# A change to a kernel

A Trainium2 kernel in raw Bass. Each change is traced through the code before it is run; then its result is given, and at the end why.

## The kernel

This version passes the check below. Parts that the changes do not touch are left out, as marked.

~~~python
from contextlib import ExitStack
import concourse.bass as bass
from concourse import mybir
ALU = mybir.AluOpType
ACT = mybir.ActivationFunctionType
AX_X = mybir.AxisListType.X
F32 = mybir.dt.float32
F32R = mybir.dt.float32r
F16 = mybir.dt.float16
P = 128
HEAD = 64
MIN_TILES = 5
EPS = 1e-5
MASKED = -1e30
DMA = 16
PARTS_OUT = 8
def wait(eng, sem, value):
    if isinstance(value, int) and value <= 0:
        return
    eng.wait_ge(sem, value)
# ... lines 21 to 28 left out
def split_lo_dve(nc, lo, src, hi, scale=None):
    if scale is None:
        return nc.vector.tensor_tensor(lo, src, f32(hi), ALU.subtract)
    return nc.vector.scalar_tensor_tensor(out=lo, in0=src, scalar=scale, in1=f32(hi),
                                          op0=ALU.mult, op1=ALU.subtract)
def three_pass(pe, out, pairs, skip=False):
# ... lines 35 to 39 left out
def layer_kernel(nc, x, ctx_t, wq, wk, wv, wo, bo, sq, sk, sv, so, router, w_gate, w_up, w_down, out):
    NTOK, D = x.shape
    TILES = NTOK // P
    DC = D // P
    _, C, TJ = ctx_t.shape
    J = TJ // 2
# ... lines 46 to 48 left out
    GROUPS = TILES // 2
    STEPS = TILES * PAIRS
    EXPERTS, _, F = w_gate.shape
    FC = F // P
    HALF = 512
    SCALE = HEAD ** -0.5
    assert REM == HEAD and DC == 2 and PAIRS == 8 and HALF == 2 * J and E == 2 * HALF
    with ExitStack() as root:
        def sem(name):
            return root.enter_context(nc.semaphore(name))
        def sbuf(stack, name, shape, dt=F32):
            return stack.enter_context(nc.sbuf_tensor(name, shape, dt))
        def psum(stack, name, shape=(P, HALF)):
            return stack.enter_context(nc.psum_tensor(name, list(shape), F32))
        ident = sbuf(root, "ident", [P, P])
        neg_half = sbuf(root, "neg_half", [P, 2])
        zero = sbuf(root, "zero", [P, 1])
        class Weights:
# ... lines 67 to 73 left out
            def split_hi(self, act, n):
                dmas, stage, hi, lo = self.jobs[n]
                act.wait_ge(self.loaded[n], DMA * len(dmas))
                split_hi_act(nc, hi, stage).then_inc(self.his, 1)
            def split_lo(self, dve, n):
                dmas, stage, hi, lo = self.jobs[n]
                dve.wait_ge(self.his, n + 1)
                split_lo_dve(nc, lo, stage, hi).then_inc(self.los, 1)
            def wait_split(self, eng, jobs):
                eng.wait_ge(self.los, jobs)
        def plain_jobs(w, hi, lo, stages):
            w = w.rearrange("(c p) n -> p c n", p=P)
            half = w.shape[1] // 2
# ... lines 87 to 90 left out
        def ln_buffers(stack, phase, rows, own=True):
            return dict(
                rows=rows,
# ... lines 94 to 102 left out
        def ln_stats(dve, ln, g):
            wait(dve, ln["s_xn"], 2 * g)
            for u in range(2):
                nc.vector.bn_stats(ln["stats"][:, u, :], ln["rows"](g, u)).then_inc(ln["s_stats"], 1)
# ... lines 107 to 112 left out
            nc.vector.tensor_scalar(ln["veps"][:], ln["mv"][:, :, 1], EPS, None, ALU.add).then_inc(ln["s_veps"], 1)
# ... lines 114 to 120 left out
                nc.vector.tensor_scalar(dst, ln["rows"](g, u), ln["mv"][:, u, 0:1],
                                        ln["rstd"][:, u:u + 1], ALU.subtract, ALU.mult).then_inc(ln["s_xn"], 1)
        MAX_TILES = 2 * TILES + 1 + (EXPERTS - 2) * MIN_TILES
        ROW = D + EXPERTS + 1
        CAP = NTOK + P
        acc = nc.dram_tensor("acc", (NTOK + P, D), F32, kind="Internal").ap()
        xs_dram = nc.dram_tensor("xs", (EXPERTS * CAP + MAX_TILES * P, ROW), F32, kind="Internal").ap()
# ... lines 128 to 137 left out
        def make_consts(pool):
            nc.gpsimd.memset(ident[:], 0.0).then_inc(s_const, 1)
            nc.gpsimd.memset(neg_half[:], -0.5).then_inc(s_const, 1)
            nc.gpsimd.memset(zero[:], 0.0).then_inc(s_const, 1)
            pool.wait_ge(s_const, 3)
            nc.gpsimd.affine_select(out=ident[:], in_=ident[:], compare_op=ALU.not_equal, fill=1.0, base=0,
                                    pattern=[[-1, P]], channel_multiplier=1).then_inc(s_const, 1)
            pool.wait_ge(s_const, CONSTS)
        with ExitStack() as ph:
            SLOTS = 3
# ... lines 148 to 197 left out
            s_raw = [sem(f"x_ctx_loaded{i}") for i in range(2)]
# ... lines 199 to 230 left out
            def absorption(t, u, p, first, look, drain, late):
# ... lines 232 to 236 left out
                if u == 0 and not drain and late and p < PAIRS - 1:
# ... lines 238 to 248 left out
            def _(sp):
                def load(t, u):
                    wait(sp, s_ctx, 3 * (t - 1))
                    wait(sp, s_rem, t - 1)
                    sp.dma_start(ctx_raw[:, u, 0, :], ctx_t[t, 0:P, :]).then_inc(s_raw[u], DMA)
                    sp.dma_start(ctx_raw[0:REM, u, 1, :], ctx_t[t, P:C, :]).then_inc(s_raw[u], DMA)
                    sp.dma_start(ctx_raw[REM:P, u, 1, :], ctx_t[t, P:C, :]).then_inc(s_raw[u], DMA)
                def load_x(g):
                    wait(sp, s_kept, DMA * (g - SLOTS + 1))
                    sp.dma_start(x_ring[:, g % SLOTS, :, :], x_dram[:, bass.ds(2 * g, 2), :]).then_inc(s_more, DMA)
                def keep_x(g):
                    sp.wait_ge(bo_added, 2 * g + 2)
                    sp.dma_start(x_mid_rows[:, bass.ds(2 * g, 2), :], x_ring[:, g % SLOTS, :, :]).then_inc(s_kept, DMA)
                sp.dma_start(x_ring[:, 0], x_dram[:, 0:2, :]).then_inc(s_x, DMA)
                sp.dma_start(wk_stage[0], wk[0:P, :].rearrange("p (k j) -> p k j", k=2)).then_inc(s_wk, DMA)
                for rows in (slice(0, REM), slice(REM, P)):
                    sp.dma_start(wk_stage[1][rows], wk[P:C, :].rearrange("p (k j) -> p k j", k=2)).then_inc(s_wk, DMA)
# ... lines 266 to 276 left out
                sp.dma_start(blank_dram, pt_sb[:, 4, 0:ROW]).then_inc(s_blank, DMA)
# ... lines 278 to 283 left out
                sp.dma_start(acc[NTOK:NTOK + P, :], blank_dram[:, 0:D]).then_inc(s_fill, DMA)
# ... lines 285 to 293 left out
                sp.wait_ge(s_kept, DMA * GROUPS)
            @block.gpsimd
            def _(pool):
                make_consts(pool)
                nc.gpsimd.memset(pt_sb[:, 4, 0:ROW - 1], 0.0).then_inc(s_blank_row, 1)
                nc.gpsimd.iota(pt_sb[:, 4, ROW - 1:ROW], pattern=[[0, 1]], base=NTOK, channel_multiplier=1,
                               allow_small_or_imprecise_dtypes=True).then_inc(s_blank_row, 1)
                def split_part(t, u, part):
                    raw = ctx_raw[:, u]
                    if part == 0:
                        pool.wait_ge(s_raw[u], 3 * DMA * (t // 2 + 1))
                        wait(pool, v_mm, PAIRS * (t - 1))
                        wait(pool, s_mm, PAIRS * (t - 1))
                        round_pool(nc, cx_hi[:, u, :], raw[:, 0, :], zero).then_inc(s_ctx, 1)
                    if part == 1:
                        round_pool(nc, cr_hi[:, u, :], raw[:, 1, :], zero).then_inc(s_ctx, 1)
# ... lines 310 to 313 left out
                def tile(t, u, first, last, look, drain=False):
                    for p in range(PAIRS):
# ... lines 316 to 328 left out
                        if p == 6 and not first:
# ... lines 330 to 332 left out
                            row = x_ring[:, (t - 1) // 2 % SLOTS, 1 - u, :]
                            nc.gpsimd.tensor_tensor(row, row, bo_b[:], ALU.add).then_inc(bo_added, 1)
# ... lines 335 to 351 left out
            def _(pe):
# ... lines 353 to 375 left out
                def values(n, u, p):
                    jt, half = p % 4, p // 4
                    wait(pe, v_done, n)
                    rows = slice(jt * P, (jt + 1) * P)
                    c = slice(half * HALF, (half + 1) * HALF)
                    three_pass(pe, v_ps[:], hi_lo(cx_hi[:, u, rows], cx_lo[:, u, rows], wv_hi[:, c], wv_lo[:, c]) + [
                        (cr_hi[:, u, rows], wv_rem[:, c]), (cr_lo[:, u, rows], wv_rem[:, c])]).then_inc(v_mm, 1)
# ... lines 383 to 406 left out
                def tile(t, u, first, last, look, drain=False):
                    for p in range(PAIRS):
# ... lines 409 to 411 left out
                        early, late = [absorption(t, u, p, first, look, drain, k) for k in (False, True)]
# ... lines 413 to 498 left out
            def _(act):
# ... lines 500 to 522 left out
                def tile(t, u, first, last, look, drain=False):
                    for p in range(PAIRS):
# ... lines 525 to 527 left out
                        early, late = [absorption(t, u, p, first, look, drain, k) for k in (False, True)]
# ... lines 529 to 538 left out
                        if (not first if p < LAG_S else cur):
# ... lines 540 to 544 left out
                            for b in range(2):
                                ex = nc.scalar.activation(p_sb[:, k, b * J:(b + 1) * J], s_ps[1 - w][:, b * J:(b + 1) * J],
                                                          ACT.Exp, bias=nmax[:, k, b:b + 1], scale=1.0,
                                                          accum_out=rsum[:, k, b:b + 1])
                            ex.then_inc(exp_done, 1)
# ... lines 550 to 573 left out
            def _(dve):
# ... lines 575 to 581 left out
                def absorbed_lo(m, pair, h, two_banks, mid=False):
# ... lines 583 to 586 left out
                    split_lo_dve(nc, rest, four(bank[REM:P, 2 * P:4 * P]), rest).then_inc(qk_done, 1)
# ... lines 588 to 591 left out
                def wk_lo_copy(pair):
                    dve.wait_ge(wk_hi_done, pair + 1)
                    split_lo_dve(nc, wkt_part(wkt_lo, pair), wk_bank(pair)[:], wkt_part(wkt_hi, pair)).then_inc(wk_done, 1)
                def tile(t, u, first, last, look, drain=False):
                    for p in range(PAIRS):
# ... lines 597 to 599 left out
                        early, late = [absorption(t, u, p, first, look, drain, k) for k in (False, True)]
# ... lines 601 to 631 left out
                        if p % 4 == 3 and (not first if p < LAG_PV else cur):
                            dve.wait_ge(ot_hi_done, 2 * t + (1 if p >= LAG_PV else 0))
                            split_lo_dve(nc, ot_part(ot_lo, p), o_ps[:], ot_part(ot_hi, p)).then_inc(ot_done, 1)
                        if p == 5 and not first:
                            dve.wait_ge(y_mm, t)
                            row = x_ring[:, (t - 1) // 2 % SLOTS, 1 - u, :]
                            nc.vector.tensor_tensor(row, y_ps[:, 0:D], row, ALU.add).then_inc(y_added, 1)
# ... lines 639 to 649 left out
                def rem_lo(t, u):
                    dve.wait_ge(s_ctx, 3 * t + 2)
                    split_lo_dve(nc, cr_lo[:, u, :], ctx_raw[:, u, 1, :], cr_hi[:, u, :]).then_inc(s_rem, 1)
                def split_wv_rem():
                    dve.wait_ge(weights.his, V_SPLIT)
                    split_lo_dve(nc, wv_rem[REM:P, :], p_flat[REM:P, E:2 * E], wv_rem[REM:P, :]).then_inc(weights.los, 1)
# ... lines 656 to 667 left out
        x_sb = sbuf(root, "x_sb", [P, TILES, D])
        mask = sbuf(root, "mask", [P, 4, P])
# ... lines 670 to 672 left out
        s_acc_stored, s_scat = sem("f_acc_stored"), sem("f_rows_scattered")
        r_raw = sbuf(root, "r_raw", [P, DC, EXPERTS])
        s_router = sem("router_loaded")
        I32 = mybir.dt.int32
        first_tile = sbuf(root, "first_tile", [P, EXPERTS + 1], I32)
        last_tile = sbuf(root, "last_tile", [P, EXPERTS], I32)
        region = sbuf(root, "region_shift", [P, EXPERTS], I32)
        pairs = sbuf(root, "pairs", [P, 1], I32)
        last_pair = sbuf(root, "last_pair", [P, 1], I32)
        part_done = sbuf(root, "part_done", [P, PARTS_OUT], I32)
        raw = sbuf(root, "e_raw", [P, 3 * DC * F])
        s_raw = [sem(f"e_raw_loaded{i}") for i in range(3)]
        w_hi = sbuf(root, "e_w_hi", [P, 2, 3 * DC * F], F32R)
        w_lo = sbuf(root, "e_w_lo", [P, 2, 3 * DC * F], F32R)
# ... lines 687 to 692 stand in the diff
                eng.dma_start(raw[:, c * GU:(c + 1) * GU].rearrange("p (c f) -> p c f", c=DC),
                              (w_gate, w_up)[c][e].rearrange("(c p) f -> p c f", p=P)).then_inc(s_raw[c], DMA)
            else:
                eng.dma_start(raw[:, 2 * GU:].rearrange("p (c d) -> p c d", c=FC),
                              w_down[e].rearrange("(c p) d -> p c d", p=P)).then_inc(s_raw[c], DMA)
        with ExitStack() as ph:
            wq_hi, wq_lo = w_hi[:, 0, 0:DC * E], w_lo[:, 0, 0:DC * E]
            wk_hi, wk_lo = w_hi[:, 1, 0:DC * E], w_lo[:, 1, 0:DC * E]
            wv_hi, wv_lo = pair_of(ph, "sv", DC * E)
            wo_hi, wo_lo = pair_of(ph, "so", PAIRS * D)
            xt_hi, xt_lo = [a[:, 1, DC * E:DC * E + 4 * DC * P].rearrange("p (x d t) -> p x d t", x=2, d=DC) for a in (w_hi, w_lo)]
# ... lines 704 to 727 left out
            qk_ps = [psum(ph, f"sqk_ps{i}") for i in range(2)]
            v_ps = psum(ph, "sv_ps")
            s_ps = [psum(ph, f"ss_ps{i}") for i in range(2)]
            t_ps = psum(ph, "st_ps")
            o_ps = psum(ph, "so_ps")
            y_ps = psum(ph, "sy_ps")
            s_zero = sem("s_kbd_zeroed")
            qk_mm, qk_hi_done, qk_done = sem("s_qk_mm"), sem("s_qk_hi"), sem("s_qk_split")
            v_mm, v_done = sem("s_v_mm"), sem("s_v_copied")
            xt_mm, xt_hi_done, xt_done = sem("s_xt_mm"), sem("s_xt_hi"), sem("s_xt_split")
            s_mm, sm_done, max_done, exp_done = sem("s_s_mm"), sem("s_masked"), sem("s_max"), sem("s_exp")
            rinv_done, norm_done = sem("s_rinv"), sem("s_norm")
            t_mm, t_done = sem("s_t_mm"), sem("s_t_copied")
# ... lines 741 to 747 stand in the diff
            base = sbuf(ph, "r_base", [P, EXPERTS])
            hist = sbuf(ph, "r_hist", [P, GROUPS + 1])
            rank = sbuf(ph, "r_rank", [P, 4, EXPERTS])
            minus2 = sbuf(ph, "r_minus2", [P, 2, EXPERTS])
            minus1 = sbuf(ph, "r_minus1", [P, 2, 1])
# ... lines 753 to 762 left out
            gates = [sbuf(ph, f"r_gate{i}", [P, 2, 1]) for i in range(3)]
# ... lines 764 to 766 left out
            hs8, hs4, hs2, hs1 = [sbuf(ph, f"r_hs{w}", [P, 2, 2, w]) for w in (8, 4, 2, 1)]
            slot = sbuf(ph, "r_slot", [P, 2, 2, 1], mybir.dt.uint32)
            r_gate, r_gate2 = sbuf(ph, "r_dma_gate", [P, 1]), sbuf(ph, "r_copy_gate", [P, 1])
            late = {n: dict(
                zip(("lg", "e", "tq", "w2"), [sbuf(ph, f"late{n}_{i}", [P, n, EXPERTS]) for i in range(4)]),
# ... lines 772 to 778 stand in the diff
            upto = sbuf(ph, "tiles_upto", [P, EXPERTS + 1])
# ... lines 780 to 785 stand in the diff
            s_rp, pre_mm, s_place, s_base = sem("r_pool_ops"), sem("r_pre_mm"), sem("r_place_done"), sem("r_base_done")
            s_rgate, chain, s_lexp = sem("r_dma_gate_done"), sem("r_late_chain"), sem("r_late_exp")
# ... lines 788 to 794 stand in the diff
                for g in range(4):
                    group(g, g % 2, first=(g == 0), look=True, look2=True)
                with eng.Fori(2, GROUPS // 2 - 1) as i:
                    for x in range(2):
                        group(2 * i + x, x, first=False, look=True, look2=True)
                for x in range(2):
                    group(GROUPS - 2 + x, x, first=False, look=(x == 0))
                group(GROUPS, 0, first=False, look=False, drain=True)
            block = ph.enter_context(nc.Block())
            @block.sync
            def _(sp):
# ... lines 806 to 810 left out
                for c in range(3):
                    load_piece(sp, 0, c)
                for e in range(EXPERTS):
                    first = e * (TILES + 1)
                    sp.dma_start(xs_tiles[first:first + MIN_TILES],
                                 blank_dram.unsqueeze(0).to_broadcast([MIN_TILES, P, ROW])).then_inc(s_fill, DMA)
                acc_rows = acc[0:NTOK, :].rearrange("(t p) d -> p t d", p=P)
                with sp.Fori(0, GROUPS) as g:
                    sp.wait_ge(y_added, g + 1)
                    sp.dma_start(acc_rows[:, bass.ds(2 * g, 2), :], x_sb[:, bass.ds(2 * g, 2), :]).then_inc(s_acc_stored, DMA)
            @block.gpsimd
            def _(pool):
                nc.gpsimd.memset(f32(kbd_hi[:]), 0.0).then_inc(s_zero, 1)
                nc.gpsimd.memset(f32(kbd_lo[:]), 0.0).then_inc(s_zero, 1)
                G = nc.gpsimd
# ... lines 826 to 850 left out
                def slots_of(g):
# ... lines 852 to 856 left out
                    wait(pool, s_scat, 4 * DMA * g)
# ... lines 858 to 871 left out
                def dma_gate(i):
                    wait(pool, s_rgate, i)
                    nc.gpsimd.tensor_tensor(r_gate[:], zero[:], zero[:], ALU.add).then_inc(s_rgate, 1)
                def scatter(index, row):
                    nc.gpsimd.indirect_dma_start(
                        out=xs_dram, out_offset=bass.IndirectOffsetOnAxis(ap=index, axis=0), in_=row,
                        in_offset=None).then_inc(s_scat, DMA)
# ... lines 879 to 903 left out
                def group(g, x, first, look, look2=False, drain=False):
                    for p in range(PAIRS):
# ... lines 906 to 913 left out
                        if p == 7 and not first:
                            wait(pool, s_xf, 2 * g - 2)
                            ln_rstd(pool, ln_f, g - 1)
                            if not drain:
                                pool.wait_ge(ln_f["s_rstd"], g)
                                G.tensor_tensor(shift_f[:], ln_f["mv"][:, :, 0], ln_f["rstd"][:], ALU.mult).then_inc(s_shift, 1)
                                pool.wait_ge(s_shift, 2 * g - 1)
                                G.tensor_tensor(shift_f[:], zero[:].to_broadcast([P, 2]), shift_f[:], ALU.subtract).then_inc(s_shift, 1)
# ... lines 922 to 925 left out
                nc.gpsimd.affine_select(out=mask[:], in_=mask[:], compare_op=ALU.is_ge, fill=MASKED, base=0,
                                        pattern=[[0, 4], [-1, P]], channel_multiplier=1).then_inc(s_mask, 1)
# ... lines 928 to 932 left out
                for e in range(EXPERTS):
                    G.memset(rank[:, :, e:e + 1], float(EXPERTS - e)).then_inc(s_rc, 1)
                    G.memset(base0[:, e:e + 1], float(e * CAP)).then_inc(s_rc, 1)
                for a, v in ((minus2, -2.0), (minus1, -1.0), (c512, 512.0), (onesf, 1.0)) + tuple((a, 1.0) for a in run):
                    G.memset(a[:], v).then_inc(s_rc, 1)
                for s, t in ((0, -4), (1, -2), (2, 2 * GROUPS - 4), (3, 2 * GROUPS - 2)):
                    for u in range(2):
                        G.iota(rows[:, s, u, ROW - 1:ROW], pattern=[[0, 1]], base=(t + u) * P, channel_multiplier=1,
                               allow_small_or_imprecise_dtypes=True).then_inc(s_rc, 1)
                G.memset(blank_sb[:, 0:ROW - 1], 0.0).then_inc(s_rc, 1)
# ... lines 943 to 948 stand in the diff
                G.memset(ones[:], 1.0).then_inc(s_rc, 1)
                pool.wait_ge(s_rc, R_CONSTS - 2)
                G.tensor_tensor(base[:], base0[:], zero[:].to_broadcast([P, EXPERTS]), ALU.add).then_inc(s_rc, 1)
                G.affine_select(out=before[:], in_=ones[:], compare_op=ALU.is_gt, fill=0.0, base=0,
# ... lines 953 to 971 stand in the diff
                    pe.wait_ge(ln["s_xn"], 2 * g + 2)
                    wait(pe, v_done, 4 * g - 2)
                    for d in range(DC):
                        for u in range(2):
                            mm = pe.transpose(v_ps[:, (2 * d + u) * P:(2 * d + u + 1) * P],
                                              ln["xn"][:, u, d * P:(d + 1) * P], ident[:])
                    mm.then_inc(xt_mm, 1)
                def group(g, x, first, look, look2=False, drain=False):
                    for p in range(PAIRS):
                        n = PAIRS * g + p
                        cur, w = not drain, p % 2
                        if cur:
# ... lines 984 to 988 left out
                            for i, (hi, lo) in enumerate(((wq_hi, wq_lo), (wk_hi, wk_lo))):
                                mm = three_pass(pe, qk_ps[w][:, i * 2 * P:(i + 1) * 2 * P], [
                                    o for d in range(DC) for o in hi_lo(
# ... lines 992 to 994 left out
                        if (not first if p < LAG_S else cur):
                            wait(pe, qk_done, n)
                            wait(pe, sm_done, n - 2)
                            for u in range(2):
                                keys = lambda kbd: kbd[:, 1 - w, u, :, :].rearrange("p h j -> p (h j)")
                                rows = slice(u * P, (u + 1) * P)
# ... lines 1001 to 1028 left out
                        if cur and w == 0:
                            half, u = p // 4, p // 2 % 2
                            rows = slice(u * P, (u + 1) * P)
# ... lines 1032 to 1042 left out
                            three_pass(pe, v_ps[:], [
                                o for d in range(DC) for o in hi_lo(
                                    xt_hi[:, x, d, rows], xt_lo[:, x, d, rows],
                                    wv_hi[:, d * E + half * HALF:d * E + (half + 1) * HALF],
                                    wv_lo[:, d * E + half * HALF:d * E + (half + 1) * HALF])]).then_inc(v_mm, 1)
# ... lines 1048 to 1094 left out
                def prefix(bank, c0, of, n):
                    pe.wait_ge(s_rc, R_CONSTS)
# ... lines 1097 to 1108 left out
                pe.wait_ge(qk_done, PAIRS * GROUPS)
                prefix(qk_ps[1], 0, late[4]["both"], 4)
                pe.wait_ge(sm_done, PAIRS * GROUPS - 1)
# ... lines 1112 to 1118 left out
            def _(act):
# ... lines 1120 to 1123 left out
                def group(g, x, first, look, look2=False, drain=False):
                    for p in range(PAIRS):
# ... lines 1126 to 1134 left out
                        if (not first if p < LAG_EXP else cur):
# ... lines 1136 to 1140 left out
                            for k in range(4):
                                ex = nc.scalar.activation(p_sb[:, s, k * P:(k + 1) * P], sm_sb[:, w, k * P:(k + 1) * P],
                                                          ACT.Exp, bias=nmax[:, s, k:k + 1], scale=1.0,
                                                          accum_out=rsum[:, s, k:k + 1])
                            ex.then_inc(exp_done, 1)
# ... lines 1146 to 1164 left out
                        if p == 1 and cur and not (early and g < 3):
                            act.wait_ge(s_lmax, g - 2)
                            for u in range(2):
                                ex = nc.scalar.activation(e_sb[:, u, :], v_ps[:, u * EXPERTS:(u + 1) * EXPERTS], ACT.Exp,
                                                          bias=lmax[:, u:u + 1], scale=1.0, accum_out=esum[:, u:u + 1])
                            ex.then_inc(s_e, 1)
# ... lines 1171 to 1173 left out
                        if p == 6 and cur and not (early and g < 2):
                            if not early or g >= 4:
                                act.wait_ge(s_scat, 4 * DMA * (g - 3))
# ... lines 1177 to 1185 left out
                        if drain and p == 5:
                            for c in range(3):
                                act.wait_ge(s_raw[c], DMA)
                                cut = slice(c * DC * F, (c + 1) * DC * F)
                                split_hi_act(nc, w_hi[:, 0, cut], raw[:, cut]).then_inc(s_whi, 1)
# ... lines 1191 to 1213 left out
                act.wait_ge(s_zero, 2)
# ... lines 1215 to 1220 left out
            def _(dve):
# ... lines 1222 to 1225 left out
                def group(g, x, first, look, look2=False, drain=False):
                    for p in range(PAIRS):
# ... lines 1228 to 1243 left out
                        if p == 6 and not first:
                            dve.wait_ge(y_mm, g)
                            tiles = x_sb[:, bass.ds(2 * g - 2, 2), :].rearrange("p u d -> p (u d)")
                            nc.vector.tensor_tensor(tiles, y_ps[:], tiles, ALU.add).then_inc(y_added, 1)
                        if (not first if p < LAG_S else cur):
                            dve.wait_ge(s_mm, n)
                            wait(dve, exp_done, n - 2)
                            nc.vector.tensor_tensor(sm_sb[:, 1 - w, :], s_ps[1 - w][:],
                                                    mask[:].rearrange("p k j -> p (k j)"), ALU.add).then_inc(sm_done, 1)
# ... lines 1253 to 1286 left out
                def placed(g, bank, c0, dst, n, done, value):
                    dve.wait_ge(pre_mm, g + 1)
                    dve.wait_ge(s_rc, R_CONSTS)
                    wait(dve, s_base, g)
                    V.tensor_tensor(dst[:], bank[:, c0:c0 + n * EXPERTS].rearrange("p (t e) -> p t e", t=n),
                                    base[:].unsqueeze(1).to_broadcast([P, n, EXPERTS]), ALU.add).then_inc(done, 1)
                    dve.wait_ge(done, value)
                    V.tensor_tensor(base[:], base[:], bank[:, c0 + n * EXPERTS:c0 + (n + 1) * EXPERTS], ALU.add).then_inc(s_base, 1)
# ... lines 1295 to 1297 left out
                    V.tensor_copy(hist[:, bass.ds(g + 1, 1)], base[:, EXPERTS - 1:EXPERTS]).then_inc(s_hist, 1)
# ... lines 1299 to 1318 left out
                def first_of_two(i):
# ... lines 1320 to 1322 left out
                    dve.wait_ge(lg_mm, GROUPS - 1 + i)
# ... lines 1324 to 1366 left out
                def slots_late(i):
                    n = 2 if i else 4
                    b = late[n]
                    if i == 0:
                        dve.wait_ge(s_rp, OPS * LATE)
                        number = rows[:, LATE % 2, :, ROW - 1:ROW]
                        V.tensor_tensor(number, number, c512[:], ALU.add).then_inc(s_late_place, 1)
                    placed(LATE + i, s_ps[0] if i else qk_ps[1], 2 * EXPERTS if i else 0, b["place"], n, s_late_place, 5 if i else 2)
# ... lines 1375 to 1379 left out
                    V.tensor_reduce(b["slot_f"][:], hots[:], AX_X, ALU.add).then_inc(s_late_place, 1)
                    dve.wait_ge(s_late_place, 7 if i else 4)
                    V.tensor_copy(b["slot"][:], b["slot_f"][:]).then_inc(s_late, 1)
# ... lines 1383 to 1385 left out
                weights.split_lo(dve, 0)
                xt_lo_copy(0, 0)
                ln_stats(dve, ln, 1)
                for n in range(1, V_SPLIT):
                    weights.split_lo(dve, n)
# ... lines 1391 to 1396 stand in the diff
                                    ALU.subtract, ALU.mult).then_inc(s_xf, 1)
                both_of_two(0)
                gates_of(0)
                slots_late(0)
                first_of_two(1)
                second_of_two(1)
                both_of_two(1)
                gates_of(1)
# ... lines 1405 to 1414 stand in the diff
                    ins.then_inc(s_tables, 1)
                    dve.wait_ge(s_tables, tables[0])
                LOG = P.bit_length() - 1
                last = EXPERTS - 1
                dve.wait_ge(s_base, LATE + 2)
                table(V.tensor_tensor(tiles[:], base[:], base0[:], ALU.subtract))
                table(V.tensor_scalar(cnt_int[:], tiles[:], float(P - 1), None, ALU.add))
                table(V.tensor_scalar(tiles_int[:], cnt_int[:], LOG, None, ALU.arith_shift_right))
                table(V.tensor_scalar(tiles[:], tiles_int[:], float(MIN_TILES), None, ALU.max))
                table(V.tensor_tensor_scan(upto[:, 1:EXPERTS + 1], onesf[:], tiles[:], 0.0, ALU.mult, ALU.add))
                table(V.tensor_copy(first_tile[:], upto[:]))
                table(V.tensor_scalar(pairs[:], first_tile[:, EXPERTS:EXPERTS + 1], 1, None, ALU.arith_shift_right))
                table(V.tensor_scalar(last_pair[:], pairs[:], 2.0, None, ALU.mult))
                table(V.tensor_scalar(last_tile[:], upto[:, 1:EXPERTS + 1], -1.0, None, ALU.add))
                table(V.tensor_tensor(region[:], region0[:], upto[:, 0:EXPERTS], ALU.subtract))
                dve.wait_ge(s_hist, LATE + 1)
                by_part = hist[:, 0:GROUPS].rearrange("p (c s) -> p c s", s=GROUPS // PARTS_OUT)[:, 1:PARTS_OUT, 0]
                done_at = part_done[:, 0:PARTS_OUT - 1]
                table(V.tensor_scalar(done_at, by_part, float(P - 1 - last * CAP), None, ALU.add))
                table(V.tensor_scalar(done_at, done_at, LOG, None, ALU.arith_shift_right))
# ... lines 1435 to 1442 stand in the diff
    TILES = NTOK // P
    DC = D // P
    GROUPS = TILES // 2
    FC = F // P
    GU = DC * F
# ... lines 1448 to 1454 stand in the diff
        "first_tile", "last_tile", "region", "pairs", "last_pair", "part_done")]
    COLS = 2 * GU + FC * D
    PIECES = 3
    CUT = COLS // PIECES
# ... lines 1459 to 1466 stand in the diff
            copy_gate, s_copy_gate = sbuf(ex, "e_copy_gate", [P, 1]), sem("e_copy_gate_done")
            token_out = sbuf(ex, "e_token_out", [P, 1], mybir.dt.uint32)
            xs_in = sbuf(ex, "e_xs_in", [P, 2 * ROW])
            xs_sb = sbuf(ex, "e_xs", [P, ROW])
            xt_hi = sbuf(ex, "e_xt_hi", [P, D], F32R)
            xt_lo = sbuf(ex, "e_xt_lo", [P, D], F32R)
            silu_sb = sbuf(ex, "e_silu", [P, F])
            h_sb = sbuf(ex, "e_h", [P, F])
            ht_hi = sbuf(ex, "e_ht_hi", [P, F], F32R)
            ht_lo = sbuf(ex, "e_ht_lo", [P, F], F32R)
            ys = sbuf(ex, "e_ys", [P, 2 * D])
            xt_ps = psum(ex, "e_xt_ps")
            g_ps = psum(ex, "e_g_ps")
            u_ps = psum(ex, "e_u_ps")
            ht_ps = psum(ex, "e_ht_ps")
            y_ps = psum(ex, "e_y_ps")
            s_moved = sem("e_xs_moved")
            s_xs, s_xs_second, xt_mm, xt_h, xt_l = sem("e_xs_loaded"), sem("e_xs_second"), sem("e_xt_mm"), sem("e_xt_hi_done"), sem("e_xt_split")
            g_mm, u_mm, silu_done, h_done = sem("e_g_mm"), sem("e_u_mm"), sem("e_silu_done"), sem("e_h_done")
# ... lines 1486 to 1491 stand in the diff
            def last_of(eng, e):
                return eng.value_load(last_tile[0:1, e:e + 1], min_val=MIN_TILES * (e + 1) - 1,
                                      max_val=MAX_TILES - MIN_TILES * (EXPERTS - 1 - e) - 1)
            def run_tiles(eng, tile):
                start = 0
                for e in range(EXPERTS):
                    bound = dict(min_val=MIN_TILES * (e + 1), max_val=MAX_TILES - MIN_TILES * (EXPERTS - 1 - e))
                    end = eng.value_load(first_tile[0:1, e + 1:e + 2], **bound)
# ... lines 1500 to 1503 left out
                    with eng.Fori(start + (PIECES + 1), end) as i:
                        tile(i, i - 1, e, e, None)
                    start, last = end, last_of(eng, e)
                return last
            block = ex.enter_context(nc.Block())
            @block.sync
            def _(sp):
# ... lines 1511 to 1518 stand in the diff
                    load_piece(sp, 1, c)
                start = 0
                for e in range(EXPERTS):
                    bound = dict(min_val=MIN_TILES * (e + 1), max_val=MAX_TILES - MIN_TILES * (EXPERTS - 1 - e))
# ... lines 1523 to 1532 stand in the diff
                    start = end
                for i in range(2):
                    sp.wait_ge(s_moved, start + i)
                    load_tile(start + i, i, s_xs)
                for c in range(PIECES):
                    sp.wait_ge(s_raw[c], DMA * EXPERTS)
                part = NTOK // PARTS_OUT
                for c in range(PARTS_OUT):
                    if c + 1 < PARTS_OUT:
                        sp.wait_ge(s_added, sp.value_load(part_done[0:1, c:c + 1], min_val=DMA * MIN_TILES * (EXPERTS - 1),
                                                          max_val=DMA * MAX_TILES))
                    else:
                        sp.wait_ge(s_added, DMA * tile_count(sp))
                    sp.dma_start(out[c * part:(c + 1) * part, :].rearrange("(b r) d -> b (r d)", b=32),
                                 acc[c * part:(c + 1) * part, :].rearrange("(b r) d -> b (r d)", b=32)).then_inc(s_out, DMA)
                sp.wait_ge(s_out, PARTS_OUT * DMA)
            @block.gpsimd
            def _(pool):
                def add_rows(i, half):
                    wait(pool, s_added, DMA * i)
                    pool.wait_ge(s_weight, i + 1)
                    pool.wait_ge(s_copy_gate, i + 1)
                    nc.gpsimd.tensor_tensor(copy_gate[:], zero[:], zero[:], ALU.add).then_inc(s_copy_gate, 1)
                    nc.gpsimd.tensor_copy(token_out[:], weight[:, bass.ds(i * TAGS + EXPERTS, 1)]).then_inc(s_out_now, 1)
                    pool.wait_ge(s_out_now, i + 1)
                    pool.wait_ge(y_copied, i + 1)
                    wait(pool, s_out_gate, i)
                    nc.gpsimd.tensor_tensor(out_gate[:], zero[:], zero[:], ALU.add).then_inc(s_out_gate, 1)
# ... lines 1561 to 1579 stand in the diff
                with pool.Fori(left, tile_count(pool)) as i:
                    add_rows(i, 0)
            @block.tensor
            def _(pe):
                def turn_x(i):
                    pe.wait_ge(s_moved, i + 1)
                    wait(pe, xt_l, i)
                    for d in range(DC):
                        mm = pe.transpose(xt_ps[:, d * P:(d + 1) * P], xs_sb[:, d * P:(d + 1) * P], ident[:])
                    mm.then_inc(xt_mm, 1)
                def turn_h(i):
                    wait(pe, h_done, i + 1)
                    wait(pe, ht_l, i)
                    for f in range(FC):
                        mm = pe.transpose(ht_ps[:, f * P:(f + 1) * P], h_sb[:, f * P:(f + 1) * P], ident[:])
                    mm.then_inc(ht_mm, 1)
                def gate_up(i, w):
                    pe.wait_ge(xt_l, i + 1)
                    for base, ps, s in ((0, g_ps, g_mm), (GU, u_ps, u_mm)):
                        three_pass(pe, ps[:], [x for d in range(DC) for x in hi_lo(
                            xt_hi[:, d * P:(d + 1) * P], xt_lo[:, d * P:(d + 1) * P],
                            w_hi[:, w, base + d * F:base + (d + 1) * F], w_lo[:, w, base + d * F:base + (d + 1) * F])]).then_inc(s, 1)
                def down(i, w):
                    pe.wait_ge(ht_l, i + 1)
                    wait(pe, y_copied, i)
                    three_pass(pe, y_ps[:, 0:D], [x for f in range(FC) for x in hi_lo(
                        ht_hi[:, f * P:(f + 1) * P], ht_lo[:, f * P:(f + 1) * P],
                        w_hi[:, w, 2 * GU + f * D:2 * GU + (f + 1) * D],
                        w_lo[:, w, 2 * GU + f * D:2 * GU + (f + 1) * D])]).then_inc(y_mm, 1)
# ... lines 1609 to 1615 left out
                pe.wait_ge(s_wlo, PIECES)
                gate_up(0, 0)
                for e in range(EXPERTS):
                    bound = dict(min_val=MIN_TILES * (e + 1), max_val=MAX_TILES - MIN_TILES * (EXPERTS - 1 - e))
                    if e:
                        pe.wait_ge(s_wlo, PIECES * (e + 1))
# ... lines 1622 to 1629 left out
            def _(act):
                def step(i):
# ... lines 1632 to 1634 left out
                    nc.scalar.copy(weight[:, bass.ds(i * TAGS, TAGS)], xs_sb[:, D:ROW]).then_inc(s_weight, 1)
# ... lines 1636 to 1643 left out
                def y_copy(i, e):
                    act.wait_ge(y_mm, i + 1)
                    wait(act, s_out_now, i)
                    nc.scalar.activation(ys[:, bass.ds((i % 2) * D, D)], y_ps[:, 0:D], ACT.Copy,
                                         scale=weight[:, bass.ds(i * TAGS + e, 1)]).then_inc(y_copied, 1)
                def tile(i, before, e, e_before, piece):
# ... lines 1650 to 1653 left out
                    later = e + 1 if e != e_before else e + 2
                    if kept is not None and later < EXPERTS:
                        act.wait_ge(s_wlo, PIECES * (later - 1) + kept + 1)
                        load_piece(nc.scalar, later, kept)
                    if piece is not None:
                        act.wait_ge(s_raw[piece], DMA * (e + 2))
# ... lines 1660 to 1666 stand in the diff
                step(1)
                last = run_tiles(act, tile)
                ht_hi_copy(last)
                y_copy(last, EXPERTS - 1)
            @block.vector
            def _(dve):
                def move(i):
# ... lines 1674 to 1679 left out
                    nc.vector.tensor_copy(xs_sb[:], xs_in[:, bass.ds(i % 2 * ROW, ROW)]).then_inc(s_moved, 1)
                def xt_lo_copy(i):
                    dve.wait_ge(xt_h, i + 1)
                    split_lo_dve(nc, xt_lo[:], xt_ps[:, 0:D], xt_hi[:]).then_inc(xt_l, 1)
# ... lines 1684 to 1688 left out
                def ht_lo_copy(i):
                    dve.wait_ge(ht_h, i + 1)
                    split_lo_dve(nc, ht_lo[:], ht_ps[:], ht_hi[:]).then_inc(ht_l, 1)
                def tile(i, before, e, e_before, piece):
                    ht_lo_copy(before)
                    product(i)
                    xt_lo_copy(i + 1)
                    move(i + 2)
                    if piece is not None:
# ... lines 1698 to 1704 stand in the diff
                xt_lo_copy(1)
                move(2)
                last = run_tiles(dve, tile)
                ht_lo_copy(last)
def kernel(**inputs):
# ... lines 1710 to 1714 left out
    B, S, D = x.shape
    _, J, C = a["ctx_768"].shape
# ... lines 1717 to 1737 left out
~~~

## The check

Each version is built for the chip and then run in the instruction-level simulator with its race detector on. The run must end, and the outputs must be finite and agree with the reference within bounds. A version can fail by a data race, a semaphore race, a deadlock, NaN or inf, wrong values, a read of memory that it has not written, or a refusal by the build. The simulator fills memory that was never written with NaN and refuses most reads of bytes that still belong to an earlier tile.

## Change 1, to the kernel above

~~~diff
--- before.py
+++ after.py
@@ -687,6 +687,10 @@
         s_whi, s_wlo = sem("e_w_hi_done"), sem("e_w_split")
         blank_sb = sbuf(root, "blank_sb", [P, ROW])
         pad_slot = sbuf(root, "pad_slot", [P, EXPERTS], mybir.dt.uint32)
+        rows = sbuf(root, "f_rows", [P, 4, 2, ROW])
+        late_slot = {n: sbuf(root, f"late{n}_slot", [P, 2, n], mybir.dt.uint32) for n in (4, 2)}
+        stage_of = sbuf(root, "e_stage_of_tile", [P, MIN_TILES], I32)
+        s_ready = sem("e_rows_ready")
         def load_piece(eng, e, c):
             GU = DC * F
             if c < 2:
@@ -741,7 +745,6 @@
             pv_mm, ot_hi_done, ot_done = sem("s_pv_mm"), sem("s_ot_hi"), sem("s_ot_split")
             y_mm, y_added = sem("s_y_mm"), sem("s_y_added")
             LATE = GROUPS - 3
-            rows = sbuf(ph, "f_rows", [P, 4, 2, ROW])
             final_t = sbuf(ph, "f_xt", [P, DC, 2 * P])
             shift_f = sbuf(ph, "f_shift", [P, 2])
             base0 = sbuf(ph, "r_base0", [P, EXPERTS])
@@ -772,7 +775,7 @@
                 col=[sbuf(ph, f"late{n}_c{i}", [P, n]) for i in range(8)],
                 hot=sbuf(ph, f"late{n}_hot", [P, 2, n, EXPERTS]), both=sbuf(ph, f"late{n}_both", [P, n, EXPERTS], F16),
                 place=sbuf(ph, f"late{n}_place", [P, n, EXPERTS]),
-                slot_f=sbuf(ph, f"late{n}_slot_f", [P, 2, n]), slot=sbuf(ph, f"late{n}_slot", [P, 2, n], mybir.dt.uint32)) for n in (4, 2)}
+                slot_f=sbuf(ph, f"late{n}_slot_f", [P, 2, n]), slot=late_slot[n]) for n in (4, 2)}
             tiles_int = sbuf(ph, "tiles_int", [P, EXPERTS], I32)
             cnt_int = sbuf(ph, "cnt_int", [P, EXPERTS], I32)
             tiles = sbuf(ph, "tiles_of", [P, EXPERTS])
@@ -780,6 +783,7 @@
             region0 = sbuf(ph, "region0", [P, EXPERTS])
             onesf = sbuf(ph, "r_onesf", [P, EXPERTS])
             row_number = sbuf(ph, "r_row_number", [P, 1])
+            full_at = sbuf(ph, "r_full_at", [P, MIN_TILES])
             s_rc, s_xf = sem("r_const"), sem("f_row_normed")
             fx_mm, fx_copied, lg_mm = sem("f_x_mm"), sem("f_x_copied"), sem("f_lg_mm")
             s_lmax, s_e, s_gap = sem("r_lmax_done"), sem("r_e_done"), sem("r_gap_exp")
@@ -788,7 +792,7 @@
             s_best, s_eq = sem("r_best_done"), sem("r_eq_done")
             s_late, s_tables, s_late_place, s_hist = sem("r_late_slots"), sem("r_tables"), sem("r_late_placed"), sem("r_hist")
             OPS, FIRST, BOTH, GAP = 29, 7, 13, 16
-            R_CONSTS = 2 * EXPERTS + 8 + 8 + 8
+            R_CONSTS = 2 * EXPERTS + 8 + 8 + 9
             LATE_EXP, LATE_BOTH, LATE_GAP, LATE_OPS = 2, 14, 18, 24
             LAG_S, LAG_EXP, LAG_NORM, LAG_T, LAG_PV = 1, 2, 3, 4, 5
             def run_groups(eng, group):
@@ -943,6 +947,8 @@
                 for a, base_ in ((blank_sb[:, ROW - 1:ROW], NTOK), (row_number[:], 0)):
                     G.iota(a, pattern=[[0, 1]], base=base_, channel_multiplier=1,
                            allow_small_or_imprecise_dtypes=True).then_inc(s_rc, 1)
+                G.iota(full_at[:], pattern=[[P, MIN_TILES]], base=P, channel_multiplier=0,
+                       allow_small_or_imprecise_dtypes=True).then_inc(s_rc, 1)
                 G.iota(region0[:], pattern=[[TILES + 1, EXPERTS]], base=0, channel_multiplier=0,
                        allow_small_or_imprecise_dtypes=True).then_inc(s_rc, 1)
                 G.memset(upto[:, 0:1], 0.0).then_inc(s_rc, 1)
@@ -953,19 +959,9 @@
                                 pattern=[[1, P]], channel_multiplier=-1).then_inc(s_rc, 1)
                 pool.wait_ge(s_rc, R_CONSTS)
                 run_groups(pool, group)
-                pool.wait_ge(s_late, 1)
-                dma_gate(LATE)
-                for t in range(4):
-                    for k in range(2):
-                        scatter(late[4]["slot"][:, k, t:t + 1], rows[:, (LATE % 2, 2)[t // 2], t % 2, :])
-                pool.wait_ge(s_late, 2)
-                dma_gate(LATE + 1)
-                for u in range(2):
-                    for k in range(2):
-                        scatter(late[2]["slot"][:, k, u:u + 1], rows[:, 3, u, :])
-                pool.wait_ge(s_late, 3)
-                dma_gate(LATE + 2)
-                scatter(pad_slot[:, 0:1], blank_sb[:])
+                pool.wait_ge(s_scat, 4 * LATE * DMA)
+                wait(pool, s_rgate, LATE)
+                nc.gpsimd.tensor_tensor(r_gate[:], zero[:], zero[:], ALU.add).then_inc(s_ready, 1)
             @block.tensor
             def _(pe):
                 def turn_x(g):
@@ -1391,6 +1387,7 @@
                 dve.wait_ge(s_mask, 3)
                 run_groups(dve, group)
                 second_of_two(0)
+                V.tensor_scalar(stage_of[:], full_at[:], base[:, 0:1], 1.0, ALU.is_gt, ALU.add)
                 dve.wait_ge(ln_f["s_rstd"], GROUPS)
                 for u in range(2):
                     V.tensor_scalar(rows[:, 3, u, 0:D], of_self(GROUPS - 1, u), ln_f["mv"][:, u, 0:1], ln_f["rstd"][:, u:u + 1],
@@ -1405,10 +1402,6 @@
                 slots_late(1)
                 dve.wait_ge(s_base, LATE + 2)
                 V.tensor_scalar(pad_slot[:], base[:], row_number[:, 0:1], None, ALU.add).then_inc(s_late, 1)
-                for c in range(3):
-                    cut = slice(c * DC * F, (c + 1) * DC * F)
-                    dve.wait_ge(s_whi, c + 1)
-                    split_lo_dve(nc, w_lo[:, 0, cut], raw[:, cut], w_hi[:, 0, cut]).then_inc(s_wlo, 1)
                 tables = [0]
                 def table(ins):
                     tables[0] += 1
@@ -1435,8 +1428,8 @@
                 table(V.tensor_scalar(done_at, done_at, upto[:, last:last + 1], float(DMA), ALU.add, ALU.mult))
         tables = dict(first_tile=first_tile, last_tile=last_tile, region=region, pairs=pairs, last_pair=last_pair, part_done=part_done)
         moe(nc, sem, sbuf, psum, xs_dram, s_scat, ident, raw, s_raw, load_piece, (w_hi, w_lo, s_whi, s_wlo),
-            (blank_sb, pad_slot), tables, w_gate.shape, acc, s_acc_stored, MAX_TILES, out)
-def moe(nc, sem, sbuf, psum, xs_dram, s_scat, ident, raw, s_raw, load_piece, split, pads, tables, shape, acc,
+            (blank_sb, pad_slot, rows, late_slot, stage_of, s_ready), zero, tables, w_gate.shape, acc, s_acc_stored, MAX_TILES, out)
+def moe(nc, sem, sbuf, psum, xs_dram, s_scat, ident, raw, s_raw, load_piece, split, unplaced, zero, tables, shape, acc,
         s_acc_stored, MAX_TILES, out):
     EXPERTS, D, F = shape
     NTOK = out.shape[0]
@@ -1448,7 +1441,7 @@
     xs_tiles = xs_dram.rearrange("(t p) r -> t p r", p=P)
     ROW = xs_tiles.shape[2]
     w_hi, w_lo, s_whi, s_wlo = split
-    blank_sb, pad_slot = pads
+    blank_sb, pad_slot, rows, late_slot, stage_of, s_ready = unplaced
     TAGS = EXPERTS + 1
     SLOT_TILES = MAX_TILES + 1
     first_tile, last_tile, region, pairs, last_pair, part_done = [tables[k] for k in (
@@ -1459,8 +1452,6 @@
     assert COLS == CUT * PIECES and MIN_TILES > PIECES + 1
     with ExitStack() as ph:
         weight = sbuf(ph, "slot_tags", [P, (SLOT_TILES + 1) * TAGS])
-        zero = sbuf(ph, "e_zero", [P, 1])
-        s_zero = sem("e_zero_set")
         with ExitStack() as ex:
             warm = sbuf(ex, "e_warm", [P, 1])
             s_warm = sem("e_silu_table")
@@ -1486,6 +1477,7 @@
             ht_mm, ht_h, ht_l = sem("e_ht_mm"), sem("e_ht_hi_done"), sem("e_ht_split")
             y_mm, y_copied, s_added = sem("e_y_mm"), sem("e_y_weighted"), sem("e_ys_added")
             s_weight, s_out_now, s_out = sem("e_weight_kept"), sem("e_token_out_set"), sem("out_stored")
+            ready_gate = sbuf(ex, "e_ready_gate", [P, 1])
             out_gate, s_out_gate = sbuf(ex, "e_out_gate", [P, 1]), sem("e_out_gate_done")
             def tile_count(eng):
                 return eng.value_load(first_tile[0:1, EXPERTS:EXPERTS + 1], min_val=MIN_TILES * EXPERTS, max_val=MAX_TILES)
@@ -1511,8 +1503,11 @@
                 def load_tile(i, row, landed):
                     sp.dma_start(xs_in[:, bass.ds(i % 2 * ROW, ROW)],
                                  xs_tiles[bass.ds(row, 1)].rearrange("t p r -> p (t r)")).then_inc(landed, DMA)
-                sp.wait_ge(s_scat, (4 * GROUPS + 1) * DMA)
+                def rows_of_tile(t):
+                    sp.wait_ge(s_ready, sp.value_load(stage_of[0:1, t:t + 1], min_val=1, max_val=2))
+                rows_of_tile(0)
                 load_tile(0, 0, s_xs)
+                rows_of_tile(1)
                 load_tile(1, 1, s_xs_second)
                 sp.wait_ge(s_wlo, PIECES)
                 for c in range(PIECES):
@@ -1523,10 +1518,14 @@
                     end = sp.value_load(first_tile[0:1, e + 1:e + 2], **bound)
                     shift = sp.value_load(region[0:1, e:e + 1], min_val=0, max_val=(TILES + 1) * e) if e else 0
                     if e == 1:
-                        sp.wait_ge(s_scat, DMA * (4 * GROUPS + EXPERTS))
+                        sp.wait_ge(s_ready, 3)
                     for i in range(0 if e else 2, MIN_TILES):
+                        if e == 0:
+                            rows_of_tile(i)
                         sp.wait_ge(s_moved, start + i)
                         load_tile(start + i, start + i + shift, s_xs)
+                    if e == 0:
+                        sp.wait_ge(s_ready, 2)
                     with sp.Fori(start + MIN_TILES, end) as i:
                         sp.wait_ge(s_moved, i)
                         load_tile(i, i + shift, s_xs)
@@ -1561,19 +1560,35 @@
                     pool.indirect_dma_start(
                         out=acc, out_offset=bass.IndirectOffsetOnAxis(ap=token_out[:], axis=0), in_=ys[:, half * D:(half + 1) * D],
                         in_offset=None, compute_op=ALU.add).then_inc(s_added, DMA)
-                nc.gpsimd.memset(zero[:], 0.0).then_inc(s_zero, 1)
-                pool.wait_ge(s_zero, 1)
-                pool.wait_ge(s_scat, (4 * GROUPS + 1) * DMA)
-                wait(pool, s_copy_gate, 0)
+                def scatter(index, row):
+                    nc.gpsimd.indirect_dma_start(
+                        out=xs_dram, out_offset=bass.IndirectOffsetOnAxis(ap=index, axis=0), in_=row,
+                        in_offset=None).then_inc(s_scat, DMA)
+                def rows_placed(dmas):
+                    pool.wait_ge(s_scat, dmas * DMA)
+                    nc.gpsimd.tensor_tensor(ready_gate[:], zero[:], zero[:], ALU.add).then_inc(s_ready, 1)
                 nc.gpsimd.tensor_tensor(copy_gate[:], zero[:], zero[:], ALU.add).then_inc(s_copy_gate, 1)
-                for e in range(1, EXPERTS):
-                    nc.gpsimd.indirect_dma_start(
-                        out=xs_dram, out_offset=bass.IndirectOffsetOnAxis(ap=pad_slot[:, e:e + 1], axis=0), in_=blank_sb[:],
-                        in_offset=None).then_inc(s_scat, DMA)
+                for t in range(4):
+                    for k in range(2):
+                        scatter(late_slot[4][:, k, t:t + 1], rows[:, ((GROUPS - 3) % 2, 2)[t // 2], t % 2, :])
+                for u in range(2):
+                    for k in range(2):
+                        scatter(late_slot[2][:, k, u:u + 1], rows[:, 3, u, :])
+                scatter(pad_slot[:, 0:1], blank_sb[:])
                 pool.wait_ge(s_acc_stored, GROUPS * DMA)
-                for half in range(2):
-                    add_rows(half, half)
-                with pool.Fori(1, pool.value_load(pairs[0:1, 0:1], min_val=MIN_TILES * EXPERTS // 2, max_val=MAX_TILES // 2)) as j:
+                PADDED = 4
+                for i in range(2 * PADDED):
+                    add_rows(i, i % 2)
+                    if i == 0:
+                        rows_placed(4 * GROUPS + 1)
+                    if i < PADDED:
+                        for e in (2 * i + 1, 2 * i + 2):
+                            if e < EXPERTS:
+                                scatter(pad_slot[:, e:e + 1], blank_sb[:])
+                    if i == PADDED:
+                        pool.wait_ge(s_ready, 2)
+                        rows_placed(4 * GROUPS + EXPERTS)
+                with pool.Fori(PADDED, pool.value_load(pairs[0:1, 0:1], min_val=MIN_TILES * EXPERTS // 2, max_val=MAX_TILES // 2)) as j:
                     for half in range(2):
                         add_rows(2 * j + half, half)
                 left = pool.value_load(last_pair[0:1, 0:1], min_val=MIN_TILES * EXPERTS // 2 * 2, max_val=MAX_TILES)
@@ -1660,7 +1675,6 @@
                         cut = slice(piece * CUT, (piece + 1) * CUT)
                         split_hi_act(nc, w_hi[:, (e + 1) % 2, cut], raw[:, cut]).then_inc(s_whi, 1)
                     y_copy(before, e_before)
-                act.wait_ge(s_zero, 1)
                 nc.scalar.activation(warm[:], zero[:], ACT.Silu).then_inc(s_warm, 1)
                 step(0)
                 rest(0)
@@ -1698,7 +1712,14 @@
                         dve.wait_ge(s_whi, PIECES * (e + 1) + piece + 1)
                         cut = slice(piece * CUT, (piece + 1) * CUT)
                         split_lo_dve(nc, w_lo[:, (e + 1) % 2, cut], raw[:, cut], w_hi[:, (e + 1) % 2, cut]).then_inc(s_wlo, 1)
+                def first_lo(c):
+                    cut = slice(c * CUT, (c + 1) * CUT)
+                    dve.wait_ge(s_whi, c + 1)
+                    split_lo_dve(nc, w_lo[:, 0, cut], raw[:, cut], w_hi[:, 0, cut]).then_inc(s_wlo, 1)
+                first_lo(0)
+                first_lo(1)
                 move(0)
+                first_lo(2)
                 xt_lo_copy(0)
                 move(1)
                 product(0)
~~~

### Trace

Step 1. Hunks in order.
- Root scope gains `rows`, `late_slot`, `stage_of`, `s_ready`; `rows` and the late slots leave `ph`.
- `full_at` is new, filled by an iota; `R_CONSTS` rises by one.
- Pool's tail loses the late scatters, their three `s_late` waits and `dma_gate` calls; it gains a wait on `s_scat` and an increment of `s_ready`.
- DVE writes `stage_of` after `second_of_two(0)`; its first `w_lo` split leaves this block.
- `moe` receives the new names and the root `zero`; `e_zero` and `s_zero` go.
- SP gates its loads on `s_ready` through `stage_of`.
- Pool in `moe` issues the late and pad scatters, with `rows_placed` and eight unrolled `add_rows`.
- ACT drops its `s_zero` wait; DVE gains `first_lo`.

Step 2. Constant count. One iota increments `s_rc` before `pool.wait_ge(s_rc, R_CONSTS - 2)`, and `R_CONSTS` grows from +8 to +9. The two increments after that wait remain the base copy and the `before` select. The count balances.

Step 3. `stage_of`. Writers of its inputs are Pool (`full_at` and the base copy) and DVE (`base`). `placed` has already waited `s_rc >= R_CONSTS`, which covers `full_at`. Is `base` settled? The `hist` copy of `base` follows each in-loop placement; the lines before it are left out, so the exact wait is unseen. The next write to `base` is in `placed(LATE, ...)`, behind `dve.wait_ge(done, value)` on a later DVE instruction. VectorE's queue is strict FIFO in the Trainium skill's GPU-independent account of queues, and the page on PSUM says so too; that wait stands behind the `stage_of` read. Operands are an fp32 `[P,1]` pointer and an immediate, legal on DVE.

Step 4. Correction to step 3: the FIFO statement is simply that ScalarE, VectorE and GpSimdE queues are strict FIFO. It alone is not completion, but the placement waits on the completion of an instruction issued after `stage_of`, and further semaphore waits (`s_tables`) follow before the block ends.

Step 5. Meaning of the value. `full_at[t] = 128(t+1)`; the result is 1 when expert 0 already holds that many rows after LATE groups, else 2. Since `base0[0]` is 0, `base[:,0]` is that count. SP's `value_load` range 1 to 2 fits. `s_ready` reaches 1 only after `s_scat >= 4*LATE*DMA`, exactly the DMAs issued by then. A stage-1 tile therefore has all 128 rows landed.

Step 6. Removed `s_late` waits. `late_slot`, `rows` and `pad_slot` are now read in the second block. DVE writes the late slots, `pad_slot` and its part of `rows` before the table chain, whose waits `dve.wait_ge(s_tables, tables[0])` follow. The second block already reads `first_tile` by `value_load` with no wait of its own, so the block boundary carries these writes. `rows` and the indices live in root, so `moe` buffers cannot land on them.

Step 7. `w_lo`. `COLS = 2*GU + FC*D = 3*DC*F`, so `CUT = DC*F`, the old cut. `first_lo(c)` waits `s_whi >= c+1` and increments `s_wlo` to 3. PE and SP both wait `s_wlo, PIECES`; SP reloads `raw` only then. DVE's first two splits need no tile, and `first_lo(2)` follows `move(0)`, which needs only tile 0. No cycle there if tile 0 is stage 1.

Step 8. Scatter counts. Before the block boundary 4·LATE DMAs were issued; the late ones add 8 + 4 = 12, pad 0 adds 1: `4*GROUPS + 1`. `rows_placed(4*GROUPS + 1)` comes before any further pad scatter, so no other DMA can meet it. Pads cover e = 1..8 under `e < EXPERTS`; with 8 experts that is 7, giving `4*GROUPS + 8`. EXPERTS is not printed as a number; `hs8, hs4, hs2, hs1` and the guard at e = 8 fit 8. With more than 9 the second count would never be met.

Step 9. Can a stage-2 tile hang? `s_ready` becomes 2 after `add_rows(0, 0)`, which waits `y_copied >= 1`. That needs `ht_lo_copy(0)`, which DVE reaches only after `move(2)`. So tiles 0, 1 and 2 must load first; were any of them stage 2, SP would wait for ever. They need 384 expert-0 rows within LATE groups. With 16 groups and 8 experts LATE is 13, and 13·512/8 is about 832. With 8 groups it would be about 320 and hang. The token count is not printed. Eight output parts over the last expert, and gating only five tiles as early, suit the larger size.

Step 10. Third stage. SP waits `s_ready, 3` before expert 1. That follows `add_rows(4)`, needing `y_copied >= 5`; DVE's `ht_lo_copy(4)` is in `tile(5)`, after `move(6)`. Tile 6 must belong to expert 0, so expert 0 needs 7 tiles, above 768 rows. An even split at 4096 tokens gives 1024 rows, 8 tiles. This is a data-dependent hang, not met by roughly balanced routing.

Step 11. DRAM overlap. Could late scatters write rows that an early load reads? Late slots lie at or past the count in `base`, and stage-1 tiles end at or below it. Pad 0 follows the final count. Pads for e >= 1 lie in other regions, and expert 1 loads after stage 3. Loads of expert 0 past tile 4 follow `sp.wait_ge(s_ready, 2)`. Earlier pad scatters also ran beside region-0 loads, so the disjointness is by actual row.

Step 12. Small places. `ready_gate` is rewritten only after `pool.wait_ge(s_ready, 2)`. `r_gate` waits `s_rgate, LATE`. Root `zero` was set under `s_const` in the first block. Unrolled tiles 0..7 then `Fori(PADDED, ...)` from tile 8 neither skip nor repeat. Space in `ph` grows by tens of bytes; `moe` gains about 8.5 KiB after larger buffers are freed.

Step 13. Weighing. No certain race or count error appears. The riskiest new access is the early load of `xs` beside the late scatters, closed by `rows_of_tile` and the `s_scat` wait ahead of `s_ready`. The remaining danger is the hang of steps 9 and 10, which depends on sizes and routing not shown. A pass is forecast, with deadlock as the alternative.

Verdict before the run: it passes the check (chance of passing: 69 in 100).

### Result

The version deadlocked.

~~~text
DeadlockException: Deadlock detected!
simulate(): machine quiescent with 5 timeline(s) still parked — deadlock:
  Core 0: SP waits for PL, PL waits for ACT, ACT waits for PE, PE waits for DVE, DVE waits for SP.
  The program has branches, so an instruction said to be still to come may never run.
  Core 0: SP is stuck at I-11589 (EventSemaphore, just before kernel.py:1504): e_rows_ready (Sem167) is 2 and must be >= 3. PL I-12730 (TensorTensor, kernel.py:1569) would add 1, but comes 5 instructions after I-12723, where PL is stuck.
  Core 0: PL is stuck at I-12723 (EventSemaphore, just before kernel.py:1559): e_y_weighted (Sem249) is 4 and must be >= 5. ACT I-13890 (Activation, kernel.py:1662) adds 1 on each pass of its loop, and ACT is stuck in that loop at I-13854; 36 more instructions would add to it.
  Core 0: ACT is stuck at I-13854 (RegisterAlu, just before kernel.py:25): e_ht_mm (Sem245) is 4 and must be >= 5. PE I-12934 (Matmult, kernel.py:1609) adds 1 on each pass of its loop, and PE is stuck in that loop at I-12923; 15 more instructions would add to it.
  Core 0: PE is stuck at I-12923 (RegisterAlu, just before kernel.py:1603): e_xs_moved (Sem235) is 6 and must be >= 7. DVE I-15588 (TensorCopy, kernel.py:1694) would add 1, but comes 2 instructions after I-15587, where DVE is stuck; 35 more instructions would add to it.
  ... the rest is left out
~~~

## Trying a fix

Step 10 found it: SP needs `e_rows_ready` 3 but has 2; PL needs `e_y_weighted` 5 but has 4, and PE lacks move 7. Only five expert-0 tiles are guaranteed, so stage three must follow `add_rows(2)`. Step 9's dependence goes by announcing stage two before `add_rows(0)`.

~~~diff
--- before.py
+++ after.py
@@ -1577,11 +1577,10 @@
                 scatter(pad_slot[:, 0:1], blank_sb[:])
                 pool.wait_ge(s_acc_stored, GROUPS * DMA)
-                PADDED = 4
+                rows_placed(4 * GROUPS + 1)
+                PADDED = 2
                 for i in range(2 * PADDED):
                     add_rows(i, i % 2)
-                    if i == 0:
-                        rows_placed(4 * GROUPS + 1)
                     if i < PADDED:
-                        for e in (2 * i + 1, 2 * i + 2):
+                        for e in range(4 * i + 1, 4 * i + 5):
                             if e < EXPERTS:
                                 scatter(pad_slot[:, e:e + 1], blank_sb[:])
~~~

`add_rows(2)` needs `y_copied` 3, hence tiles up to 4, all loaded before the `s_ready` 3 wait. Four pads after each of the first two adds still give `4 * GROUPS + EXPERTS` with eight experts, and the loop resumes at pair 2. Stage two now waits only on scatters and stored `acc` rows. A race or wrong value later in `moe`, hidden by the deadlock, is the remaining risk; a pass is likely. Chance of passing: 86 in 100.

The patched version passed the check.

The pass bears out stage three after `add_rows(2)`; stage two ahead of every `add_rows` was not run alone, and no chip ran the patched version. The patch cures the cycle. It gives up the first add's overlap with the late scatters and bunches the pads. "must follow `add_rows(2)`" is false: that is the latest place. "Four pads after each" is too: with eight experts the second batch has three.

## Why change 1 failed

The rule comes from the code: tile i's output needs `move(i + 2)`, so a gate raised after it may hold back only tile i + 3 or later. Before the change every pad scatter was issued ahead of the first `add_rows`, so SP's wait on `s_scat` needed no tile. A chip would hang too: the Trainium skill's hang-debugging page lists unsatisfiable semaphore waits as a cause.

The trace in hindsight. Step 10 derived the cycle and its condition, "expert 0 needs 7 tiles", then dropped it as "a data-dependent hang, not met by roughly balanced routing". That rested on "An even split at 4096 tokens gives 1024 rows, 8 tiles", a token count not printed. The printed bound `min_val=MIN_TILES * (e + 1)` with `MIN_TILES = 5` lets expert 0 end after five tiles, and the run had six. Measuring the need (7) against that bound (5) would have shown before the run that the code allows the hang. Step 13 kept the hang as the remaining danger, but forecast a pass without making this comparison.

Step 9's other cycle, `s_ready` reaching 2 only after `add_rows(0, 0)`, was not met in the failing run. The patched version does not have it, because `rows_placed(4 * GROUPS + 1)` stands ahead of every `add_rows`.

To carry over. When a change makes a load wait for a signal raised after an earlier tile's output, count the lookahead of the tile pipeline and compare the tiles it needs with the smallest tile count the code's own bounds allow, not with an expected average.
